# A change to a kernel

A Trainium2 kernel in raw Bass. Each change is traced through the code before it is run; then its result is given, and at the end why.

## The kernel

This version passes the check below. Parts that the changes do not touch are left out, as marked.

~~~python
from contextlib import ExitStack
import numpy as np
import concourse.bass as bass
from concourse import mybir
ALU = mybir.AluOpType
ACT = mybir.ActivationFunctionType
AX = mybir.AxisListType
F32 = mybir.dt.float32
F16 = mybir.dt.float16
BF16 = mybir.dt.bfloat16
P = 128
S = 100
E = 512
KC = E // P
H = 16
D = 128
HG = 4
NHG = H // HG
GB = 5
X_SCALE = 16.0
W_SCALE = 64.0
V_SCALE = 8.0
F = 1408
FC = F // P
NE = 8
R = 16
L = 128
CD = E // H
# ... lines 29 to 34 stand in the diff
    assert nb * S % n == 0
    return n, nb * S // n
class Tile:
    def __init__(self, count, hg, t, tm, ahead):
        self.count, self.hg, self.t, self.tm, self.ahead = count, hg, t, tm, ahead
        self.cols = slice(t * tm, (t + 1) * tm)
def first_tiles(nb, count, ahead):
    nt, tm = tiles_of(nb)
    return [Tile(count + t, 0, t, tm, ahead) for t in range(nt)]
def attention_plan(nb, nxt):
    nt, tm = tiles_of(nb)
    steps = NHG * nb
    proj, turn, wo = ([[] for _ in range(steps)] for _ in range(3))
    for hg in range(NHG):
# ... lines 49 to 52 left out
        for tile in tiles:
            at = hg * nb + (tile.t if nb > nt else 0)
            proj[at].append(tile)
            turn[at + (nb > nt)].append(tile)
        for t in range(nt):
            last = -(-(t + 1) * tm // S) - 1
            wo[min(hg * nb + last + 1, steps - 1)].append(hg * nt + t)
    return proj, turn, wo
def decoder_layer(nc, x, wq, wk, wv, wo, q_scale, k_scale, ctxT_in, cwq, cwkv_in, cwo, wg, wu, wd,
                  ag, au, ad, bg, bu, bd, wr, x1, out):
    NB = x.shape[0] // S
    FULL, REST = NB // GB, NB % GB
    NT, TM = tiles_of(GB)
    GS = GB * S
    with ExitStack() as ctx:
        def sb(name, shape, dt):
            return ctx.enter_context(nc.sbuf_tensor(name, shape, dt))
        def sem(name):
            return ctx.enter_context(nc.semaphore(name))
        mem = sb("mem", [P, MEM], F32)
        class Cut:
            def __init__(self, at):
                self.at = at
            def __call__(self, shape, dt=F32):
                n = int(np.prod(shape))
                words = n if dt == F32 else (n + 1) // 2
                ap = mem[:, self.at:self.at + words]
                self.at += words
                assert self.at <= MEM, self.at
                if dt != F32:
                    ap = ap.bitcast(dt)
                names = "abcd"[:len(shape)]
                sizes = {k: v for k, v in zip(names, shape)}
                return ap.rearrange(f"p ({' '.join(names)}) -> p {' '.join(names)}", **sizes)
        cut = Cut(0)
        ident = cut([P])
        ident16 = cut([P], BF16)
        mask = cut([HG, S], BF16)
        half = cut([16])
        one = cut([1])
# ... lines 93 to 109 stand in the diff
        v = cut([2, HG * D])
        qk = cut([2, 2 * HG, D])
        sq = cut([2 * HG, D])
        probs = cut([2, HG, S])
        pT = cut([HG, S])
        bst = cut([NT, 6])
        mv = cut([NT, 2])
        var = cut([NT])
        rstd = cut([NT])
# ... lines 119 to 123 left out
        rden = cut([HG])
        cut = Cut(phase_start)
# ... lines 126 to 148 stand in the diff
        coT_hi, coT_lo = cut([KC, GS], F16), cut([KC, GS], F16)
        nrm = Cut(cut.at)([NT, E])
        qpT = cut([KC, GS])
        ckT = cut([KC, GS])
        cv = cut([GB, E])
# ... lines 154 to 158 left out
        cut = Cut(shared_end)
# ... lines 160 to 172 left out
        ps = ctx.enter_context(nc.psum_tensor("ps", [P, 8, 512], F32))
# ... lines 174 to 186 left out
        N_STEP, N_QK = NHG * GB, NHG * NT
# ... lines 188 to 199 left out
        for nb in (GB, REST):
# ... lines 201 to 203 left out
        def out_tiles_at(b, nb, last_nb):
            done = [sum(map(sum, OUT_AT[nb][:n])) // (FC + 1) for n in (max(b - 1, 0), b)]
            return range(*done) if last_nb else range(0)
        QP_BANKS = (0, 1, 4, 5)
        def early_tiles(nb):
            nt, tm = tiles_of(nb)
# ... lines 210 to 222 stand in the diff
            return ap if len(ap.shape) == 2 else ap.rearrange("p a b -> p (a b)")
        def add_pieces(hi, lo, src, chunks, width):
            step = max(1, 2048 // width)
            src = src.rearrange("(c p) n -> p c n", p=P)
            for a in range(0, chunks, step):
# ... lines 228 to 250 stand in the diff
                nt, tm = tiles_of(nb)
                return dram[bass.ds(t0, nt * tm), :].rearrange("(t p) e -> p t e", p=tm)
# ... lines 253 to 258 stand in the diff
                ahead = rows_of(x[GS:, :], t0, nxt) if nxt else None
# ... lines 260 to 265 stand in the diff
                sp.wait_ge(s["x1"], g * 16 + 16)
                if nxt:
                    load(xres, ahead, nxt, "xres")
            load(xin, rows_of(x, 0, GB), GB, "xin")
# ... lines 270 to 280 stand in the diff
                stage, slot, _ = stage_of(n)
                sp.dma_start(stage, src).then_inc(s[f"wld{slot}"], 16)
# ... lines 283 to 302 stand in the diff
                b0 = sp.snap(g * GB) if nxt == GB else g * GB
                if nxt:
                    ahead, keys = rows_of(x1[GS:, :], t0, nxt), keys_of(b0, nxt, GB)
                    sp.wait_ge(c["v"], g * GB + nb)
                    load_keys(keys, nxt)
                    sp.wait_ge(c["moved"], g + 1)
                    sp.wait_ge(c["yn"], g * 2 * NT + 2 * nt)
                    load_rows(yn, ahead, nxt, "yn_in")
                    sp.wait_ge(c["lnT"], (g + 1) * 2 * NT + tiles_of(nxt)[0])
                    load_rows(yn, ahead, nxt, "y")
# ... lines 313 to 321 stand in the diff
            sp.wait_ge(c["out"], 16 * (FULL + (REST > 0)))
        @block.gpsimd
        def _(pool):
# ... lines 325 to 327 left out
            pool.affine_select(out=ident[:, :], in_=ident[:, :], compare_op=ALU.not_equal, fill=1.0,
                               base=0, pattern=[[-1, P]], channel_multiplier=1).then_inc(s["ident"], 1)
# ... lines 330 to 357 left out
            def group(g, nb, nxt):
                proj, _, _ = attention_plan(nb, nxt)
# ... lines 360 to 400 left out
            def cross_attention(g, nb, last_nb):
                nt, tm = tiles_of(nb)
                for b in range(nb):
                    for i in range(4):
                        pool.wait_ge(c["rden"], g * 4 * GB + 4 * b + i + 1)
                        pool.tensor_tensor(cprobs[0:S, i, :, :], cprobs[0:S, i, :, :],
                                           crden[0:S, i, :].unsqueeze(2).to_broadcast([S, HG, S]),
                                           ALU.mult).then_inc(c["norm"], 1)
# ... lines 409 to 413 left out
                pool.tensor_tensor(y[0:tm, 0:nt, :], yn[0:tm, 0:nt, :],
                                   one[0:tm, :].unsqueeze(2).to_broadcast([tm, nt, E]),
                                   ALU.mult).then_inc(c["moved"], 1)
# ... lines 417 to 420 left out
        def _(act):
            def split_hi(first, last):
# ... lines 423 to 432 stand in the diff
                               ps_T[:, t % 2, 0:KC * tm].rearrange("p (c t) -> p c t", c=KC),
                               ACT.Copy).then_inc(s["xhi"], 1)
            def take_raw(b_qk, tile):
                u, tm = tile.count, tile.tm
                src = ps_qk[0:tm, :, :].rearrange("p a (h d) -> p (a h) d", d=D)
# ... lines 438 to 440 left out
                act.activation(sq[0:tm, :, :], src, ACT.Square).then_inc(s["sq"], 1)
                if u >= 2:
                    act.wait_ge(s["qkT"], b_qk + u - 1)
                act.activation(qk[0:tm, u % 2, :, :], src, ACT.Copy).then_inc(s["raw"], 1)
            def take_qT(b_qk, tile):
                act.wait_ge(s["qkT"], b_qk + tile.count + 1)
                act.activation(qkT[:, 0, :, tile.cols],
                               ps_T[:, 0, 0:HG * tile.tm].rearrange("p (h t) -> p h t", h=HG),
                               ACT.Copy, scale=qks[:, 2:3]).then_inc(s["qTe"], 1)
# ... lines 450 to 453 left out
            def take_v(b_step, n):
# ... lines 455 to 457 left out
                act.activation(v[0:S, n % 2, :], ps_vw[0:S, :], ACT.Copy,
                               scale=V_SCALE / (X_SCALE * W_SCALE)).then_inc(s["ve"], 1)
            def group(g, nb, nxt):
                proj, turn, _ = attention_plan(nb, nxt)
                b_step, b_qk, steps = g * N_STEP, g * N_QK, NHG * nb
                for n in range(steps):
# ... lines 464 to 467 left out
                    act.activation(pT[0:S, :, :], ps_pT[0:S, 0:HG * S].rearrange(
                        "p (h t) -> p h t", h=HG), ACT.Copy).then_inc(s["pTe"], 1)
# ... lines 470 to 485 stand in the diff
            tiles = first_tiles(GB, 0, True)
            for tile in tiles:
# ... lines 488 to 491 left out
            take_qT(0, tiles[-1])
            exponentials(0, 0)
# ... lines 494 to 503 stand in the diff
                               ps[:, bank, 0:KC * tm].rearrange("p (c t) -> p c t", c=KC),
                               ACT.Copy).then_inc(c["lnhi"], 1)
            def cross_attention(g, nb, last_nb):
                nt, tm = tiles_of(nb)
# ... lines 508 to 510 left out
                for b in range(nb):
                    act.wait_ge(c["v"], g * GB + b + 1)
                    act.activation(cv[0:S, b, :], ps[0:S, 2 + b % 2, :], ACT.Copy,
                                   scale=CV_SCALE).then_inc(c["ve"], 1)
                if last_nb:
                    act.wait_ge(c["dsum"], g)
                    act.activation(d_hi[:, 0:last_nb * S], tmp[:, 0, 0:last_nb * S],
                                   ACT.Copy).then_inc(c["dhi"], 1)
                for m in range(KC):
                    act.wait_ge(c["qp"], g * KC + m + 1)
                    act.activation(qpT[:, m, 0:gs], ps[:, QP_BANKS[m], 0:gs], ACT.Copy,
                                   scale=float(CD) ** -0.5 / (X_SCALE * W_SCALE)
                                   ).then_inc(c["qpe"], 1)
                for b in range(nb + 1):
                    for i in range(4):
                        if b:
# ... lines 527 to 530 left out
                            act.activation(cpT[0:S, r % 2, :, :],
                                           ps[0:S, 4 + i % 2, 0:HG * S].rearrange(
                                               "p (h t) -> p h t", h=HG),
                                           ACT.Copy).then_inc(c["pTe"], 1)
                        if b < nb:
# ... lines 536 to 541 stand in the diff
                                       ps[:, 6, 0:KC * S].rearrange("p (c t) -> p c t", c=KC),
                                       ACT.Copy).then_inc(c["ohi"], 1)
                for t in range(nt):
                    row_hi(g * 2 * NT + nt, t, tm, t)
            def layer(g, nb, nxt):
# ... lines 547 to 551 left out
                for k in range(4):
                    act.wait_ge(c["mT"], g * 4 + k + 1)
                    act.activation(msk[:, k, 0:gs], ps[:, 2 + k % 2, 0:gs],
                                   ACT.Copy).then_inc(c["mTe"], 1)
                for i in range(4):
                    act.wait_ge(c["am"], g * 4 + i + 1)
                    act.activation(am_hi[:, i, 0:gs], tmp[:, i, 0:gs], ACT.Copy).then_inc(c["ahi"], 1)
# ... lines 559 to 564 left out
                for j in range(FC):
# ... lines 566 to 571 left out
                    act.activation(gate[:, 0, 0:gs], ps[:, 0, 0:gs], ACT.Silu,
                                   scale=1 / (X_SCALE * W_SCALE)).then_inc(c["sg0"], 1)
# ... lines 574 to 579 left out
                    act.activation(ub[:, 0:gs], ps[:, 1, 0:gs], ACT.Copy,
                                   scale=H_SCALE / (X_SCALE * W_SCALE)).then_inc(c["ub"], 1)
                    half_h(0, j)
                    for i in (1, 2):
                        act.wait_ge(c["gs"], g * 2 * FC + 2 * j + i)
                        act.activation(gate[:, i, 0:gs], gate[:, i, 0:gs], ACT.Silu,
                                       scale=1 / (X_SCALE * W_SCALE)).then_inc(c["sgs"], 1)
# ... lines 587 to 590 left out
                else:
                    act.wait_ge(c["dsum"], g + 1)
                    act.activation(d_hi[:, 0:gs], tmp[:, 0, 0:gs], ACT.Copy).then_inc(c["dhi"], 1)
# ... lines 594 to 596 left out
        def _(dve):
            def split_lo(first, last):
                for n in range(first, last):
                    dve.wait_ge(s["whi"], n + 1)
# ... lines 601 to 606 stand in the diff
                for t in range(nt):
                    dve.bn_stats(bst[0:tm, t, :], xin[0:tm, t, :]).then_inc(s["bst"], 1)
                dve.wait_ge(s["bst"], g * NT + nt)
                dve.memset(var[0:tm, 0:nt], 0.0)
                for t in range(nt):
                    dve.bn_aggr(mv[0:tm, t, :], bst[0:tm, t, :]).then_inc(s["mv"], 1)
                dve.wait_ge(s["mv"], g * NT + nt)
                dve.tensor_scalar(var[0:tm, 0:nt], mv[0:tm, 0:nt, 1], 1e-5, 1 / X_SCALE ** 2, ALU.add,
                                  ALU.mult).then_inc(s["var"], 1)
            def ln_rows(g, nb):
                nt, tm = tiles_of(nb)
                dve.wait_ge(s["rstd"], g + 1)
                for t in range(nt):
                    dve.tensor_scalar(xin[0:tm, t, :], xin[0:tm, t, :], mv[0:tm, t, 0:1],
                                      rstd[0:tm, t:t + 1], ALU.subtract,
                                      ALU.mult).then_inc(s["xn"], 1)
# ... lines 623 to 628 left out
            def next_rows(b_t, nb):
                cols = slice(0, nb * S)
                dve.wait_ge(s["xlo"], b_t + tiles_of(nb)[0])
                dve.tensor_copy(xT_hi[:, :, cols], xTn_hi[:, :, cols]).then_inc(s["xTc"], 1)
                dve.tensor_copy(xT_lo[:, :, cols], xTn_lo[:, :, cols]).then_inc(s["xTc"], 1)
# ... lines 634 to 653 left out
            def subtract_max(b_step, n):
# ... lines 655 to 660 left out
                dve.tensor_tensor(probs[0:S, n % 2, :, :], sc,
                                  mx[0:S, :].unsqueeze(2).to_broadcast([S, HG, S]),
                                  ALU.subtract).then_inc(s["sub"], 1)
            def inverse_sum(b_step, n):
                dve.wait_ge(s["exp"], b_step + n + 1)
                dve.tensor_reduce(den[0:S, :], probs[0:S, n % 2, :, :], AX.X,
                                  ALU.add).then_inc(s["den"], 1)
# ... lines 668 to 671 left out
            def add_wo(b_qk, w, t, tm):
                dve.wait_ge(s["w"], b_qk + w + 1)
                if w:
                    dve.wait_ge(s["add"], b_qk + w)
# ... lines 676 to 681 stand in the diff
                b_step, b_qk, steps = g * N_STEP, g * N_QK, NHG * nb
                for n in range(steps):
                    for w in (wo_at[n - 1] if n else []):
                        if w == 0:
                            dve.wait_ge(s["xres"], g * 16 + 16)
# ... lines 687 to 689 left out
                    ready = proj[n - 1] if n and nb > nt else []
                    for tile in ready:
                        mean_square(b_qk, tile)
                    if n + 1 < steps or nxt:
# ... lines 694 to 705 stand in the diff
                            scale_qk(b_qk, tile)
                    if nxt and n == STATS_AT:
# ... lines 708 to 712 left out
                        next_rows(g * NT + NT, nxt)
                    for tile in turn[n]:
# ... lines 715 to 720 stand in the diff
            ln_rows(0, GB)
            for t in range(NT):
# ... lines 723 to 725 left out
            dve.tensor_tensor(qks[:, 2:3], qks[:, 0:1], qks[:, 1:2], ALU.mult).then_inc(s["qks"], 1)
# ... lines 727 to 734 left out
            take_kT(0, tiles[-1])
            subtract_max(0, 0)
# ... lines 737 to 776 stand in the diff
                dve.wait_ge(c["yp"], g * NT + t + 1)
                dve.scalar_tensor_tensor(out=y[0:tm, t, :], in0=ps[0:tm, 7, :],
                                         scalar=1 / (H_SCALE * W_SCALE), in1=y[0:tm, t, :],
                                         op0=ALU.mult, op1=ALU.add).then_inc(c["add"], 1)
            def sum_down(g, gs):
                dve.wait_ge(c["ad"], g * FC + FC)
                for i in range(2):
                    dve.scalar_tensor_tensor(out=tmp[:, i, 0:gs], in0=ps[:, 6 + i, 0:gs],
                                             scalar=LORA / W_SCALE, in1=msk[:, 2 + i, 0:gs],
                                             op0=ALU.mult, op1=ALU.mult).then_inc(c["dt"], 1)
                dve.wait_ge(c["dt"], g * 2 + 2)
                dve.tensor_tensor(tmp[:, 0, 0:gs], tmp[:, 0, 0:gs], tmp[:, 1, 0:gs],
                                  ALU.add).then_inc(c["dsum"], 1)
                dve.wait_ge(c["dhi"], g + 1)
                dve.tensor_tensor(d_lo[:, 0:gs], tmp[:, 0, 0:gs], d_hi[:, 0:gs],
                                  ALU.subtract).then_inc(c["dlo"], 1)
            def cross_attention(g, nb, last_nb):
# ... lines 794 to 828 left out
                def add_residual(t):
                    dve.wait_ge(c["w"], g * NT + t + 1)
                    dve.scalar_tensor_tensor(out=yn[0:tm, t, :], in0=ps[0:tm, t, :],
                                             scalar=1 / (CV_SCALE * W_SCALE), in1=yn[0:tm, t, :],
                                             op0=ALU.mult, op1=ALU.add).then_inc(c["x2"], 1)
# ... lines 834 to 838 left out
                for b in range(nb + 1):
                    for t in out_tiles_at(b, nb, last_nb):
                        add_out(g - 1, t, tiles_of(last_nb)[1])
                    if b < nb:
                        for i in range(4):
                            shift_scores(b, i)
# ... lines 845 to 850 stand in the diff
                            add_residual(t)
                            if k == 1:
# ... lines 853 to 870 left out
            def layer(g, nb, nxt):
# ... lines 872 to 917 left out
                def lo_h(i, j):
                    dve.wait_ge(c["hhi"], g * 3 * FC + 3 * j + i + 1)
                    hi = hb_hi[:, j, 0:gs] if i == 0 else hs_hi[:, i - 1, 0:gs]
                    lo = hb_lo[:, j, 0:gs] if i == 0 else hs_lo[:, i - 1, 0:gs]
                    dve.tensor_tensor(lo, hh[:, i, 0:gs], hi, ALU.subtract).then_inc(c["hlo"], 1)
                for j in range(FC):
# ... lines 924 to 926 left out
                    for i in (1, 2):
# ... lines 928 to 934 left out
                        dve.scalar_tensor_tensor(out=up[:, i - 1, 0:gs], in0=ps[:, 2 * i + 1, 0:gs],
                                                 scalar=H_SCALE / (X_SCALE * W_SCALE),
                                                 in1=ub[:, 0:gs], op0=ALU.mult,
                                                 op1=ALU.add).then_inc(c["us"], 1)
# ... lines 939 to 947 left out
                    cross_attention(g + 1, nxt, nb)
                else:
# ... lines 950 to 957 stand in the diff
        def _(pe):
            pe.wait_ge(s["ident"], 1)
            def three(out_ap, pairs, first=True):
                mm = None
                for i, (ah, al, bh, bl) in enumerate(pairs):
# ... lines 963 to 966 left out
            def turn_rows(b_t, t, tm, b_qk=0, turned=0):
# ... lines 968 to 973 left out
                for c_ in range(KC):
                    mm = pe.transpose(ps_T[:, t % 2, c_ * tm:(c_ + 1) * tm],
                                      xin[0:tm, t, c_ * P:(c_ + 1) * P], ident[0:tm, 0:tm])
                mm.then_inc(s["lnT"], 1)
# ... lines 978 to 984 stand in the diff
                    pe.wait_ge(s["raw"], b_qk + u)
# ... lines 986 to 992 stand in the diff
                pe.wait_ge(s["qkn"], b_qk + u + 1)
                if u:
# ... lines 995 to 1009 left out
                                   qkT[:, 1, h, b * S:(b + 1) * S], start=True, stop=True)
                mm.then_inc(s["s"], 1)
# ... lines 1012 to 1019 stand in the diff
                proj, turn, wo_at = attention_plan(nb, nxt)
                b_step, b_qk, steps = g * N_STEP, g * N_QK, NHG * nb
# ... lines 1022 to 1032 left out
                for n in range(steps):
                    hg, b = (n + 1) // nb, (n + 1) % nb
                    own = n + 1 < steps
# ... lines 1036 to 1046 left out
                    if own or nxt:
                        pe.wait_ge(s["ve"], b_step + n + 1)
                        if added:
                            pe.wait_ge(s["add"], b_qk + added)
                        if own:
                            project_v(b_step, n + 1, hg, b)
                        else:
                            pe.wait_ge(s["xTc"], g * 2 + 4)
# ... lines 1055 to 1059 left out
                    for h in range(HG):
                        mm = pe.matmul(ps_o[:, h * S:(h + 1) * S],
                                       v[0:S, n % 2, h * D:(h + 1) * D],
                                       pT[0:S, h, :], start=True, stop=True)
# ... lines 1064 to 1070 stand in the diff
                        h_, t = w // nt, w % nt
                        b_last = -(-(t + 1) * tm // S) - 1
                        pe.wait_ge(s["olo"], b_step + h_ * nb + b_last + 1)
                        pe.wait_ge(s["ve"], b_step + n + 1 + (own or nxt > 0))
                        if w:
# ... lines 1076 to 1082 stand in the diff
                        turn_tiles(n)
                if nxt:
                    pe.wait_ge(s["add"], b_qk + NHG * nt)
            for t in range(NT):
                turn_rows(0, t, TM)
            pe.wait_ge(s["wlo"], 2)
# ... lines 1089 to 1094 left out
            scores(0, 0, 0, GB, 0, 0)
            pe.wait_ge(s["xTc"], 2)
            pe.wait_ge(s["wlo"], 3)
# ... lines 1098 to 1104 stand in the diff
            def turn_row(count, src, t, tm, bank):
                pe.wait_ge(c["yn"], count + t + 1)
                for e in range(KC):
                    mm = pe.transpose(ps[:, bank, e * tm:(e + 1) * tm],
                                      src[0:tm, t, e * P:(e + 1) * P], ident[0:tm, 0:tm])
# ... lines 1110 to 1113 left out
            def project_out(g, piece, tm):
# ... lines 1115 to 1118 left out
                elif j == 0:
                    pe.wait_ge(c["add"], g * NT + t)
# ... lines 1121 to 1248 left out
                    pe.wait_ge(c["add"], (g - 1) * NT + tiles_of(last_nb)[0])
            def layer(g, nb, nxt):
# ... lines 1251 to 1284 left out
                else:
                    down_factors(g, gs, FC - 1)
# ... lines 1287 to 1292 stand in the diff
           L0_ffn_Wd, L0_ffn_Wr, L0_ffn_Ag, L0_ffn_Bg, L0_ffn_Au, L0_ffn_Bu, L0_ffn_Ad, L0_ffn_Bd):
    import concourse.bacc as bacc
# ... lines 1295 to 1297 left out
    B = x.shape[0]
# ... lines 1299 to 1323 left out
    args = [nc.dram_tensor(f"in_{n}", a.shape, F32, kind="ExternalInput").ap()
            for n, a in laid.items()]
    args.append(nc.dram_tensor("x1", (B * S, E), F32, kind="Internal").ap())
    args.append(nc.dram_tensor("out", (B * S, E), F32, kind="ExternalOutput").ap())
# ... lines 1328 to 1330 left out
~~~

## The check

Each version is built for the chip and then run in the instruction-level simulator with its race detector on. The run must end, and the outputs must be finite and agree with the reference within bounds. A version can fail by a data race, a semaphore race, a deadlock, NaN or inf, wrong values, a read of memory that it has not written, or a refusal by the build. The simulator fills memory that was never written with NaN and refuses most reads of bytes that still belong to an earlier tile.

## Change 1, to the kernel above

~~~diff
--- before.py
+++ after.py
@@ -29,6 +29,7 @@
 CV_SCALE = 32.0
 H_SCALE = 8.0
 LORA = 2.0
+BLOCK = KC * 4 * HG * D
 MEM = 53200
 def tiles_of(nb):
     n = -(-nb * S // P)
@@ -93,17 +94,20 @@
         qks = cut([4])
         rank = cut([NT, NE])
         phase_start = cut.at
-        wqkv_hi = cut([KC, 3, H * D], F16)
-        wqkv_lo = cut([KC, 3, H * D], F16)
-        stages = Cut(cut.at)([4, KC, 512])
-        wo_hi = cut([H, E], F16)
-        wo_lo = cut([H, E], F16)
+        stages = Cut(cut.at + (NHG - 1) * BLOCK)([4, KC, 512])
+        wqkv_hi, wqkv_lo, wo_hi, wo_lo = ([None] * NHG for _ in range(4))
+        for hg in range(NHG):
+            wqkv_hi[hg], wqkv_lo[hg] = cut([KC, 3, HG * D], F16), cut([KC, 3, HG * D], F16)
+            wo_hi[hg], wo_lo[hg] = cut([HG, E], F16), cut([HG, E], F16)
+            assert cut.at == phase_start + (hg + 1) * BLOCK
+        xres = cut([NT, E])
+        stage_b = Cut(cut.at)([2, 2048])
         xin = cut([NT, E])
-        xres = cut([NT, E])
+        xTn_hi = cut([KC, GS], F16)
+        xTn_lo = cut([KC, GS], F16)
+        cut([48])
         xT_hi = cut([KC, GS], F16)
         xT_lo = cut([KC, GS], F16)
-        xTn_hi = cut([KC, GS], F16)
-        xTn_lo = cut([KC, GS], F16)
         qkT = cut([2, HG, GS + 12])[:, :, :, 0:GS]
         oT_hi = cut([HG, GS], F16)
         oT_lo = cut([HG, GS], F16)
@@ -126,23 +130,27 @@
         cwq_hi, cwq_lo = cut([KC, E], F16), cut([KC, E], F16)
         cwo_hi, cwo_lo = cut([KC, E], F16), cut([KC, E], F16)
         cwkv = cut([2 * E])
-        wg_hi, wg_lo = cut([KC, F], F16), cut([KC, F], F16)
-        wu_hi, wu_lo = cut([KC, F], F16), cut([KC, F], F16)
-        wd_hi, wd_lo = cut([FC, E], F16), cut([FC, E], F16)
+        wr_hi, wr_lo = cut([KC, NE], F16), cut([KC, NE], F16)
         ag_hi, ag_lo = cut([KC, P], F16), cut([KC, P], F16)
         au_hi, au_lo = cut([KC, P], F16), cut([KC, P], F16)
         ad_hi, ad_lo = cut([FC, P], F16), cut([FC, P], F16)
+        block_ends = [(6, cut.at)]
         bg_hi, bg_lo = cut([F], F16), cut([F], F16)
         bu_hi, bu_lo = cut([F], F16), cut([F], F16)
+        wg_hi, wg_lo = cut([KC, F], F16), cut([KC, F], F16)
+        block_ends.append((12, cut.at))
+        wu_hi, wu_lo = cut([KC, F], F16), cut([KC, F], F16)
+        yn = cut([NT, E])
+        ctxT = cut([GS])
+        stats = [cut([NT, 6]), cut([NT, 2]), cut([NT]), cut([NT])]
+        block_ends.append((16, cut.at))
         bd_hi, bd_lo = cut([E], F16), cut([E], F16)
-        wr_hi, wr_lo = cut([KC, NE], F16), cut([KC, NE], F16)
-        stats = [cut([NT, 6]), cut([NT, 2]), cut([NT]), cut([NT])]
+        wd_hi, wd_lo = cut([FC, E], F16), cut([FC, E], F16)
+        block_ends.append((20, cut.at))
+        for k, (_, end) in enumerate(block_ends):
+            assert end <= phase_start + (k + 1) * BLOCK
         y = cut([NT, E])
         yT_hi, yT_lo = cut([KC, GS], F16), cut([KC, GS], F16)
-        part_start = cut.at
-        stage_b = Cut(part_start)([2, 2048])
-        yn = cut([NT, E])
-        ctxT = cut([GS])
         hb_hi, hb_lo = cut([FC, GS], F16), cut([FC, GS], F16)
         d_hi, d_lo = cut([GS], F16), cut([GS], F16)
         shared_end = cut.at
@@ -210,13 +218,15 @@
             return [t for t in range(nt) if -(-(t + 1) * tm // S) <= nb - 1]
         w_src = [w.rearrange("(c p) n -> p c n", p=P) for w in (wq, wk, wv)]
         wo_src = wo.rearrange("(h d) n -> d h n", d=D)
-        PIECES = [(m, hg) for hg in range(NHG) for m in range(3)] + [(3, hg) for hg in range(NHG)]
-        N_QKV = 3 * NHG
+        LAST = NHG - 1
+        PIECES = ([(m, hg) for hg in range(LAST) for m in range(3)]
+                  + [(3, hg) for hg in range(LAST)] + [(m, LAST) for m in range(4)])
+        N_STAGED = 4 * LAST
         SPLIT_AT = (6, 8, 10, 12, 14)
         def stage_of(n):
-            if n < N_QKV:
+            if n < N_STAGED:
                 return stages[:, n % 4, :, :], n % 4, n // 4 + 1
-            k = n - N_QKV
+            k = n - N_STAGED
             return (xin if k % 2 else xres)[:, :, :], 4 + k % 2, k // 2 + 1
         B_PIECES = []
         def flat(ap):
@@ -228,23 +238,28 @@
                 b = min(chunks, a + step)
                 B_PIECES.append((flat(hi)[:, a * width:b * width], flat(lo)[:, a * width:b * width],
                                  src[:, a:b, :], (b - a), width))
-        add_pieces(cwq_hi, cwq_lo, cwq, KC, E)
-        add_pieces(cwo_hi, cwo_lo, cwo, KC, E)
-        add_pieces(wr_hi, wr_lo, wr, KC, NE)
-        add_pieces(ag_hi, ag_lo, ag, KC, P)
-        add_pieces(au_hi, au_lo, au, KC, P)
-        add_pieces(wg_hi, wg_lo, wg, KC, F)
-        add_pieces(wu_hi, wu_lo, wu, KC, F)
-        add_pieces(bg_hi, bg_lo, bg, 1, F)
-        add_pieces(bu_hi, bu_lo, bu, 1, F)
-        add_pieces(ad_hi, ad_lo, ad, FC, P)
-        add_pieces(wd_hi, wd_lo, wd, FC, E)
-        add_pieces(bd_hi, bd_lo, bd, 1, E)
+        for args in ((cwq_hi, cwq_lo, cwq, KC, E), (cwo_hi, cwo_lo, cwo, KC, E),
+                     (wr_hi, wr_lo, wr, KC, NE), (ag_hi, ag_lo, ag, KC, P),
+                     (au_hi, au_lo, au, KC, P), (ad_hi, ad_lo, ad, FC, P),
+                     (bg_hi, bg_lo, bg, 1, F), (bu_hi, bu_lo, bu, 1, F),
+                     (wg_hi, wg_lo, wg, KC, F), (wu_hi, wu_lo, wu, KC, F),
+                     (bd_hi, bd_lo, bd, 1, E), (wd_hi, wd_lo, wd, FC, E)):
+            add_pieces(*args)
+        assert len(B_PIECES) == 20
+        B_FIRST = 6
+        B_IN_A = 15
+        def beside_step(n, nb, place, nxt):
+            k, i = divmod(n - 1, nb)
+            if nxt or n <= nb or i > 1 or (k == 3 and i):
+                return []
+            return [6 * k - 6 + 3 * i + place]
+        def block_of(n):
+            return next(k for k, (pieces, _) in enumerate(block_ends) if n < pieces)
         LINKS = 18
         def piece(m, hg, hi):
             if m < 3:
-                return (wqkv_hi if hi else wqkv_lo)[:, :, m, hg * 512:(hg + 1) * 512]
-            return (wo_hi if hi else wo_lo)[:, hg * HG:(hg + 1) * HG, :]
+                return (wqkv_hi if hi else wqkv_lo)[hg][:, :, m, :]
+            return (wo_hi if hi else wo_lo)[hg][:, :, :]
         @block.sync
         def _(sp):
             def rows_of(dram, t0, nb):
@@ -253,6 +268,28 @@
             def load(buffer, src, nb, signal):
                 nt, tm = tiles_of(nb)
                 sp.dma_start(buffer[0:tm, 0:nt, :], src).then_inc(s[signal], 16)
+            def keys_of(b0, nb, skip=0):
+                return ctxT_in[skip:, :, 0:S][bass.ds(b0, nb), :, :].rearrange("b l k -> l b k")
+            def load_rows(buffer, src, nb, signal):
+                nt, tm = tiles_of(nb)
+                sp.dma_start(buffer[0:tm, 0:nt, :], src).then_inc(c[signal], 16)
+            def load_keys(src, nb):
+                sp.dma_start(ctxT[:, 0:nb * S].rearrange("l (b k) -> l b k", b=nb),
+                             src).then_inc(c["ctx"], 16)
+            def load_pieces(first, last, group_start=0):
+                for n in range(first, last):
+                    _, _, src, chunks, width = B_PIECES[n]
+                    if n >= 2:
+                        sp.wait_ge(c["wlo"], n - 1)
+                    if n == 3:
+                        sp.wait_ge(s["w"], group_start + tiles_of(REST or GB)[0])
+                        sp.dma_start(cwkv[:, :], cwkv_in).then_inc(c["wkv"], 16)
+                    if n == 13:
+                        sp.wait_ge(s["w"], group_start + 3 * tiles_of(REST or GB)[0])
+                        load_rows(yn, rows_of(x1, 0, GB), GB, "yn_in")
+                        load_keys(keys_of(0, GB), GB)
+                    sp.dma_start(stage_b[:, n % 2, 0:chunks * width].rearrange(
+                        "p (c n) -> p c n", c=chunks), src).then_inc(c[f"wld{n % 2}"], 16)
             def group(g, nb, nxt):
                 nt, tm = tiles_of(nb)
                 t0 = sp.snap(g * GS) if nxt == GB else g * GS
@@ -260,6 +297,9 @@
                 if nxt:
                     sp.wait_ge(s["lnT"], g * NT + nt)
                     load(xin, ahead, nxt, "xin")
+                else:
+                    sp.wait_ge(s["xTc"], 2 * g + 2)
+                    load_pieces(0, B_IN_A, g * N_QK)
                 sp.wait_ge(s["add"], g * N_QK + NHG * nt)
                 b0 = sp.snap(g * GB) if nxt == GB else g * GB
                 sp.dma_start(rows_of(x1, b0 * S, nb), xres[0:tm, 0:nt, :]).then_inc(s["x1"], 16)
@@ -270,11 +310,11 @@
             sp.dma_start(qks[:, 0:1], q_scale).then_inc(s["scales"], 16)
             sp.dma_start(qks[:, 1:2], k_scale).then_inc(s["scales"], 16)
             for n, (m, hg) in enumerate(PIECES):
-                if 4 <= n < N_QKV:
+                if 4 <= n < N_STAGED:
                     sp.wait_ge(s["wlo"], n - 3)
-                elif n >= N_QKV + 2:
+                elif n >= N_STAGED + 2:
                     sp.wait_ge(s["wlo"], n - 1)
-                elif n == N_QKV + 1:
+                elif n == N_STAGED + 1:
                     sp.wait_ge(s["lnT"], NT)
                 src = (w_src[m][:, :, hg * 512:(hg + 1) * 512] if m < 3
                        else wo_src[:, hg * HG:(hg + 1) * HG, :])
@@ -283,20 +323,6 @@
             sp.wait_ge(s["wlo"], len(PIECES))
             load(xres, rows_of(x, 0, GB), GB, "xres")
             over_groups(sp, group)
-            sp.dma_start(cwkv[:, :], cwkv_in).then_inc(c["wkv"], 16)
-            for n, (_, _, src, chunks, width) in enumerate(B_PIECES):
-                if n >= 2:
-                    sp.wait_ge(c["wlo"], n - 1)
-                sp.dma_start(stage_b[:, n % 2, 0:chunks * width].rearrange(
-                    "p (c n) -> p c n", c=chunks), src).then_inc(c[f"wld{n % 2}"], 16)
-            def keys_of(b0, nb, skip=0):
-                return ctxT_in[skip:, :, 0:S][bass.ds(b0, nb), :, :].rearrange("b l k -> l b k")
-            def load_rows(buffer, src, nb, signal):
-                nt, tm = tiles_of(nb)
-                sp.dma_start(buffer[0:tm, 0:nt, :], src).then_inc(c[signal], 16)
-            def load_keys(src, nb):
-                sp.dma_start(ctxT[:, 0:nb * S].rearrange("l (b k) -> l b k", b=nb),
-                             src).then_inc(c["ctx"], 16)
             def layer(g, nb, nxt):
                 nt, tm = tiles_of(nb)
                 t0 = sp.snap(g * GS) if nxt == GB else g * GS
@@ -313,9 +339,7 @@
                 sp.wait_ge(c["add"], g * NT + nt)
                 b0 = sp.snap(g * GB) if nxt == GB else g * GB
                 sp.dma_start(rows_of(out, b0 * S, nb), y[0:tm, 0:nt, :]).then_inc(c["out"], 16)
-            sp.wait_ge(c["wlo"], len(B_PIECES))
-            load_rows(yn, rows_of(x1, 0, GB), GB, "yn_in")
-            load_keys(keys_of(0, GB), GB)
+            load_pieces(B_IN_A, len(B_PIECES))
             sp.wait_ge(c["lnT"], NT)
             load_rows(yn, rows_of(x1, 0, GB), GB, "y")
             over_groups(sp, layer)
@@ -423,10 +447,18 @@
                 for n in range(first, last):
                     stage, slot, fills = stage_of(n)
                     act.wait_ge(s[f"wld{slot}"], 16 * fills)
-                    if n == N_QKV:
-                        act.wait_ge(s["wlo"], N_QKV)
+                    if n == N_STAGED:
+                        act.wait_ge(s["wlo"], N_STAGED)
                     act.activation(piece(*PIECES[n], True), stage, ACT.Copy,
                                    scale=W_SCALE).then_inc(s["whi"], 1)
+            def split_b_hi(n):
+                hi, _, _, chunks, width = B_PIECES[n]
+                act.wait_ge(c[f"wld{n % 2}"], 16 * (n // 2 + 1))
+                if n in (0, 6, 12, 16):
+                    act.wait_ge(s["w"], (FULL - (not REST)) * N_QK
+                                + (block_of(n) + 1) * tiles_of(REST or GB)[0])
+                act.activation(hi, stage_b[:, n % 2, 0:chunks * width], ACT.Copy,
+                               scale=W_SCALE).then_inc(c["whi"], 1)
             def rows_hi(b_t, t, tm):
                 act.wait_ge(s["lnT"], b_t + t + 1)
                 act.activation(xTn_hi[:, :, t * tm:(t + 1) * tm],
@@ -470,16 +502,22 @@
                     if n + 1 < steps or nxt:
                         exponentials(b_step, n + 1)
                         take_v(b_step, n + 1)
+                    for n_b in beside_step(n, nb, 0, nxt):
+                        split_b_hi(n_b)
                     act.wait_ge(s["o"], b_step + n + 1)
                     act.activation(oT_hi[:, :, b * S:(b + 1) * S],
                                    ps_o[:, 0:HG * S].rearrange("p (h t) -> p h t", h=HG),
                                    ACT.Copy).then_inc(s["ohi"], 1)
+                    for n_b in beside_step(n, nb, 1, nxt):
+                        split_b_hi(n_b)
                     for tile in proj[n]:
                         take_raw(b_qk, tile)
                     for tile in turn[n]:
                         take_qT(b_qk, tile)
                     for t in turned_at(n, nxt):
                         rows_hi(g * NT + NT, t, tiles_of(nxt)[1])
+                    for n_b in beside_step(n, nb, 2, nxt):
+                        split_b_hi(n_b)
             for t in range(NT):
                 rows_hi(0, t, TM)
             split_hi(0, SPLIT_AT[0])
@@ -494,10 +532,6 @@
             take_v(0, 0)
             split_hi(SPLIT_AT[-1], len(PIECES))
             over_groups(act, group)
-            for n, (hi, _, _, chunks, width) in enumerate(B_PIECES):
-                act.wait_ge(c[f"wld{n % 2}"], 16 * (n // 2 + 1))
-                act.activation(hi, stage_b[:, n % 2, 0:chunks * width], ACT.Copy,
-                               scale=W_SCALE).then_inc(c["whi"], 1)
             def row_hi(count, t, tm, bank):
                 act.wait_ge(c["lnT"], count + t + 1)
                 act.activation(yT_hi[:, :, t * tm:(t + 1) * tm],
@@ -536,6 +570,8 @@
                             act.wait_ge(c["sub"], g * 4 * GB + 4 * b + i + 1)
                             act.activation(cprobs[0:S, i, :, :], cprobs[0:S, i, :, :],
                                            ACT.Exp).then_inc(c["exp"], 1)
+                    if not last_nb and B_IN_A + b < len(B_PIECES):
+                        split_b_hi(B_IN_A + b)
                     if b:
                         act.wait_ge(c["pv"], g * 4 * GB + 4 * b)
                         act.activation(coT_hi[:, :, (b - 1) * S:b * S],
@@ -601,6 +637,12 @@
                     dve.scalar_tensor_tensor(out=piece(*PIECES[n], False), in0=stage_of(n)[0],
                                              scalar=W_SCALE, in1=piece(*PIECES[n], True),
                                              op0=ALU.mult, op1=ALU.subtract).then_inc(s["wlo"], 1)
+            def split_b_lo(n):
+                hi, lo, _, chunks, width = B_PIECES[n]
+                dve.wait_ge(c["whi"], n + 1)
+                dve.scalar_tensor_tensor(out=lo, in0=stage_b[:, n % 2, 0:chunks * width],
+                                         scalar=W_SCALE, in1=hi, op0=ALU.mult,
+                                         op1=ALU.subtract).then_inc(c["wlo"], 1)
             def ln_stats(g, nb):
                 nt, tm = tiles_of(nb)
                 dve.wait_ge(s["xin"], g * 16 + 16)
@@ -676,6 +718,35 @@
                 dve.scalar_tensor_tensor(out=xres[0:tm, t, :], in0=ps_vw[0:tm, :],
                                          scalar=1.0 / (V_SCALE * W_SCALE), in1=xres[0:tm, t, :],
                                          op0=ALU.mult, op1=ALU.add).then_inc(s["add"], 1)
+            def row_stats(count, a, b, tm):
+                bst, mv, var, _ = stats
+                for t in range(a, b):
+                    dve.bn_stats(bst[0:tm, t, :], yn[0:tm, t, :]).then_inc(c["bst"], 1)
+                dve.wait_ge(c["bst"], count + b - a)
+                dve.memset(var[0:tm, a:b], 0.0)
+                for t in range(a, b):
+                    dve.bn_aggr(mv[0:tm, t, :], bst[0:tm, t, :]).then_inc(c["mv"], 1)
+                dve.wait_ge(c["mv"], count + b - a)
+                dve.tensor_scalar(var[0:tm, a:b], mv[0:tm, a:b, 1], 1e-5, 1 / X_SCALE ** 2,
+                                  ALU.add, ALU.mult).then_inc(c["var"], 1)
+            def norm_row(out_rows, t, tm, rstd_count):
+                _, mv, _, rstd = stats
+                dve.wait_ge(c["rstd"], rstd_count)
+                dve.tensor_scalar(out_rows[0:tm, t, :], yn[0:tm, t, :], mv[0:tm, t, 0:1],
+                                  rstd[0:tm, t:t + 1], ALU.subtract, ALU.mult).then_inc(c["yn"], 1)
+            def row_lo(count, t, tm, bank):
+                dve.wait_ge(c["lnhi"], count + t + 1)
+                dve.tensor_tensor(yT_lo[:, :, t * tm:(t + 1) * tm],
+                                  ps[:, bank, 0:KC * tm].rearrange("p (c t) -> p c t", c=KC),
+                                  yT_hi[:, :, t * tm:(t + 1) * tm], ALU.subtract).then_inc(c["lnlo"], 1)
+            def first_stats(g, nb):
+                nt, tm = tiles_of(nb)
+                dve.wait_ge(c["yn_in"], g * 16 + 16)
+                row_stats(g * 2 * NT, 0, nt, tm)
+            def first_rows(g, nb):
+                nt, tm = tiles_of(nb)
+                for t in range(nt):
+                    norm_row(yn, t, tm, g * (NT + 1) + 1)
             def group(g, nb, nxt):
                 nt, tm = tiles_of(nb)
                 proj, turn, wo_at = attention_plan(nb, nxt)
@@ -694,12 +765,16 @@
                         inverse_sum(b_step, n + 1)
                     for tile in ready:
                         scale_qk(b_qk, tile)
+                    for n_b in beside_step(n, nb, 0, nxt):
+                        split_b_lo(n_b)
                     b = n % nb
                     dve.wait_ge(s["ohi"], b_step + n + 1)
                     dve.tensor_tensor(oT_lo[:, :, b * S:(b + 1) * S],
                                       ps_o[:, 0:HG * S].rearrange("p (h t) -> p h t", h=HG),
                                       oT_hi[:, :, b * S:(b + 1) * S],
                                       ALU.subtract).then_inc(s["olo"], 1)
+                    for n_b in beside_step(n, nb, 1, nxt):
+                        split_b_lo(n_b)
                     if nb == nt:
                         for tile in proj[n]:
                             mean_square(b_qk, tile)
@@ -715,6 +790,11 @@
                         take_kT(b_qk, tile)
                     for t in turned_at(n, nxt):
                         rows_lo(g * NT + NT, t, tiles_of(nxt)[1])
+                    for n_b in beside_step(n, nb, 2, nxt):
+                        split_b_lo(n_b)
+                if not nxt:
+                    first_stats(0, GB)
+                    first_rows(0, GB)
                 for w in wo_at[steps - 1]:
                     add_wo(b_qk, w, w % nt, tm)
             ln_stats(0, GB)
@@ -737,40 +817,6 @@
             inverse_sum(0, 0)
             split_lo(SPLIT_AT[-1], len(PIECES))
             over_groups(dve, group)
-            for n, (hi, lo, _, chunks, width) in enumerate(B_PIECES):
-                dve.wait_ge(c["whi"], n + 1)
-                dve.scalar_tensor_tensor(out=lo, in0=stage_b[:, n % 2, 0:chunks * width],
-                                         scalar=W_SCALE, in1=hi, op0=ALU.mult,
-                                         op1=ALU.subtract).then_inc(c["wlo"], 1)
-            def row_stats(count, a, b, tm):
-                bst, mv, var, _ = stats
-                for t in range(a, b):
-                    dve.bn_stats(bst[0:tm, t, :], yn[0:tm, t, :]).then_inc(c["bst"], 1)
-                dve.wait_ge(c["bst"], count + b - a)
-                dve.memset(var[0:tm, a:b], 0.0)
-                for t in range(a, b):
-                    dve.bn_aggr(mv[0:tm, t, :], bst[0:tm, t, :]).then_inc(c["mv"], 1)
-                dve.wait_ge(c["mv"], count + b - a)
-                dve.tensor_scalar(var[0:tm, a:b], mv[0:tm, a:b, 1], 1e-5, 1 / X_SCALE ** 2,
-                                  ALU.add, ALU.mult).then_inc(c["var"], 1)
-            def norm_row(out_rows, t, tm, rstd_count):
-                _, mv, _, rstd = stats
-                dve.wait_ge(c["rstd"], rstd_count)
-                dve.tensor_scalar(out_rows[0:tm, t, :], yn[0:tm, t, :], mv[0:tm, t, 0:1],
-                                  rstd[0:tm, t:t + 1], ALU.subtract, ALU.mult).then_inc(c["yn"], 1)
-            def row_lo(count, t, tm, bank):
-                dve.wait_ge(c["lnhi"], count + t + 1)
-                dve.tensor_tensor(yT_lo[:, :, t * tm:(t + 1) * tm],
-                                  ps[:, bank, 0:KC * tm].rearrange("p (c t) -> p c t", c=KC),
-                                  yT_hi[:, :, t * tm:(t + 1) * tm], ALU.subtract).then_inc(c["lnlo"], 1)
-            def first_stats(g, nb):
-                nt, tm = tiles_of(nb)
-                dve.wait_ge(c["yn_in"], g * 16 + 16)
-                row_stats(g * 2 * NT, 0, nt, tm)
-            def first_rows(g, nb):
-                nt, tm = tiles_of(nb)
-                for t in range(nt):
-                    norm_row(yn, t, tm, g * (NT + 1) + 1)
             def add_out(g, t, tm):
                 if t == 0:
                     dve.wait_ge(c["moved"], g + 1)
@@ -845,6 +891,8 @@
                             if i:
                                 sum_probs(b, i - 1)
                         sum_probs(b, 3)
+                        if not last_nb and B_IN_A + b < len(B_PIECES):
+                            split_b_lo(B_IN_A + b)
                     else:
                         dve.wait_ge(c["y"], g * 16 + 16)
                         for k, t in enumerate(early):
@@ -950,8 +998,6 @@
                     sum_down(g, gs)
                     for t in range(nt):
                         add_out(g, t, tm)
-            first_stats(0, GB)
-            first_rows(0, GB)
             cross_attention(0, GB, 0)
             over_groups(dve, layer)
         @block.tensor
@@ -978,7 +1024,6 @@
             def project_qk(b_qk, b_t, tile):
                 u, tm = tile.count, tile.tm
                 hi, lo = (xTn_hi, xTn_lo) if tile.ahead else (xT_hi, xT_lo)
-                cols = slice(tile.hg * 512, (tile.hg + 1) * 512)
                 if tile.ahead:
                     pe.wait_ge(s["xlo"], b_t + tile.t + 1)
                 if u:
@@ -986,7 +1031,8 @@
                 for m in range(2):
                     mm = three(ps_qk[0:tm, m, :], [
                         (hi[:, e, tile.cols], lo[:, e, tile.cols],
-                         wqkv_hi[:, e, m, cols], wqkv_lo[:, e, m, cols]) for e in range(KC)])
+                         wqkv_hi[tile.hg][:, e, m, :], wqkv_lo[tile.hg][:, e, m, :])
+                        for e in range(KC)])
                 mm.then_inc(s["qkp"], 1)
             def turn_qk(b_qk, tile):
                 u, tm = tile.count, tile.tm
@@ -1012,8 +1058,8 @@
             def project_v(b_step, n, hg, b):
                 three(ps_vw[0:S, :], [
                     (xT_hi[:, e, b * S:(b + 1) * S], xT_lo[:, e, b * S:(b + 1) * S],
-                     wqkv_hi[:, e, 2, hg * 512:(hg + 1) * 512],
-                     wqkv_lo[:, e, 2, hg * 512:(hg + 1) * 512])
+                     wqkv_hi[hg][:, e, 2, :],
+                     wqkv_lo[hg][:, e, 2, :])
                     for e in range(KC)]).then_inc(s["vp"], 1)
             def group(g, nb, nxt):
                 nt, tm = tiles_of(nb)
@@ -1064,7 +1110,7 @@
                     mm.then_inc(s["o"], 1)
                     for tile in proj[n]:
                         project_qk(b_qk, g * NT + NT, tile)
-                    late = nb > nt and not proj[n] and own
+                    late = own and (nb == nt or not proj[n])
                     if not late:
                         turn_tiles(n)
                     for w in wo_at[n]:
@@ -1076,7 +1122,7 @@
                             pe.wait_ge(s["add"], b_qk + w)
                         three(ps_vw[0:tm, :], [
                             (oT_hi[:, h, t * tm:(t + 1) * tm], oT_lo[:, h, t * tm:(t + 1) * tm],
-                             wo_hi[:, h_ * HG + h, :], wo_lo[:, h_ * HG + h, :])
+                             wo_hi[h_][:, h, :], wo_lo[h_][:, h, :])
                             for h in range(HG)]).then_inc(s["w"], 1)
                         added += 1
                     if late:
@@ -1098,7 +1144,7 @@
             project_v(0, 0, 0, 0)
             pe.wait_ge(s["wlo"], len(PIECES))
             over_groups(pe, group)
-            pe.wait_ge(c["wlo"], len(B_PIECES))
+            pe.wait_ge(c["wlo"], B_FIRST)
             pe.wait_ge(c["wkv"], 16)
             pe.wait_ge(c["mask"], 5)
             pe.wait_ge(c["rank"], NE)
@@ -1287,6 +1333,7 @@
                     for piece in range(nt * (FC + 1)):
                         project_out(g, piece, tm)
             cross_attention(0, GB, 0)
+            pe.wait_ge(c["wlo"], len(B_PIECES))
             over_groups(pe, layer)
 def kernel(x, ctx_512, L0_attn_wq, L0_attn_wk, L0_attn_wv, L0_attn_wo, L0_attn_q_scale,
            L0_attn_k_scale, L0_xattn_Wq, L0_xattn_Wkv_expand, L0_xattn_Wout, L0_ffn_Wg, L0_ffn_Wu,
~~~

### Trace

1. Hunks in order.
- Constants: `BLOCK = KC * 4 * HG * D` = 8192 words.
- Phase A memory: the weights become four blocks, `stages` lies over block 3, `xres` moves before `xin`, `stage_b` lies over `xin`, `xTn_hi`, `xTn_lo` and a 48-word pad.
- Phase B memory: weights are reordered with `block_ends`; `yn`, `ctxT` and `stats` move among them; `y` and `yT` follow `wd`.
- `PIECES`, `N_STAGED`, `B_PIECES`, `beside_step`, `block_of`, `piece`: new indices.
- sp: `load_pieces(0, 15, ...)` inside the last group, the other five pieces after it; waits on `xTc`, `w` and `c["wlo"]`.
- act: `split_b_hi` in the last group and in the first `cross_attention`.
- dve: `split_b_lo` likewise; `first_stats` and `first_rows` move before the last `add_wo`.
- pe: per-block weights, a new `late`, first wait `c["wlo"]` 6, second wait 20 before the layers.

2. Sizes of phase A, counted in words from `phase_start`. A block is 2 × 3072 + 2 × 1024 = 8192, so the assertion holds. `stages` is 4 × 4 × 512 = 8192 at 24576, which is exactly block 3. `xres` is 32768 to 34816. `tiles_of(5)` gives 4 tiles of 125 rows, so `xin` is 2048 words, `xTn_hi` and `xTn_lo` are 1000 each, and the pad makes 4096. `stage_b` is therefore 34816 to 38912. Growth is 48 words; the total cannot be formed because lines 119 to 123 are left out.

3. First weight load. Does splitting into block 3 destroy a stage still being read? `N_STAGED` is 12, and pieces 12 to 15 go through `xres` and `xin`. act waits `s["wlo"]` 12 before it writes the first of them, so all `stages` reads have ended. Closed.

4. Phase B layout. cwq 2048, cwo 2048, cwkv 1024, wr 32, ag 512, au 512, ad 1408: end 7584, below 8192. bg and bu add 2816, wg 5632: end 16032, below 16384. wu 5632, `yn` 2048, `ctxT` 500, stats 40: end 24252, below 24576. bd 512, wd 5632: end 30396, below 32768. Piece counts are 6, then 1+1+4 = 12, then 16, then 1+3 = 20, so the assertion on 20 holds. After this, `y` is 30396 to 32444, `yT_hi` is 32444 to 33444, `yT_lo` is 33444 to 34444. `hb` is 34444 to 39944. So `yT` lies over `xres` and `hb` lies over `stage_b`. Both need an ordering, taken below.

5. Blocks overwritten during the last group. Pieces 0, 6, 12 and 16 wait for `s["w"]` of `b_qk + (block + 1) * nt`. The Trainium skill's TensorE page states that matmuls start and complete in program order, so the last output product of head group k also ends its earlier weight reads. Piece 12 starts at 16032, inside block 1, but waits for block 2. Piece 16 starts in block 2 and waits for block 3. Closed.

6. Trips of `beside_step`. For a last group of `nb` = 2, n = 3 gives pieces 0, 1, 2; n = 4 gives 3, 4, 5; n = 5 and 6 give 6 to 11; n = 7 gives 12, 13, 14. Fifteen pieces in order, the number sp loads. A remainder of one sequence would break the list, but the batch size is not printed. Can act at n = 3 hang on `w` ≥ b_qk + 2? PE issues that product at step 2, needing `olo` of step 1 and `ve` of step 3, both produced by act and DVE by then. For piece 12 at n = 7 the product is at step 6. No cycle there.

7. `late` with `nb == nt`. The output product moves ahead of `turn_tiles`. It waits for `olo` of an earlier step, an earlier `add`, and `ve`, which act gives before `take_raw`. None of these needs the turn of the same step. Closed.

8. First use of `stage_b`. sp waits `xTc` 2g + 2, so both copies out of `xTn` have ended, and through `xlo` and `lnT` so have the transposes of `xin`. The ahead projections by PE also read `xTn`; the lines that tie them to the copies (634 to 653, 708 to 712) are partly left out. This stays unsettled and carries no verdict.

9. `yn` and `ctxT`. At piece 13 sp waits `w` ≥ group_start + 3·nt, then loads into block 2. For a batch of more than one group, group 0's rows in `x1` were already confirmed by `sp.wait_ge(s["x1"], ...)`. `first_stats` waits `yn_in`, so the statistics are covered too.

10. The end of the last group on each engine.
- DVE runs `first_stats(0, GB)` and `first_rows(0, GB)`, incrementing `c["yn"]` to 4, and only afterwards `for w in wo_at[steps - 1]: add_wo(...)`, which writes `xres`.
- PE has no `s["add"]` wait at the end, since `if nxt:` guards it. Its last product waits only for the add before it.
- PE then waits `c["wlo"]` 6, `wkv`, `mask` and `rank`. Six splits finished and `cwkv` was issued in the middle of the group. The removed wait for 20 had been reachable only after DVE had finished the group.
- `turn_row` waits `c["yn"]`, already 4, so PE can transpose at once and raise `c["lnT"]`.
- act `row_hi` waits only `c["lnT"]` and writes `yT_hi[:, :, t * tm:(t + 1) * tm]`.

11. Does that write meet live `xres`? For chunk c the row of `yT_hi` starts at 32444 + 250c. Chunk 1 is 32694 to 32944, chunk 2 is 32944 to 33194, chunk 3 is 33194 to 33444. With `nt` = 2 the store reads `xres` 32768 to 33792, and the last `add_wo` reads and writes 33280 to 33792. Both overlap. With `nt` = 4 the store's read still overlaps.

12. Is there a chain from the store to `row_hi`? sp does `sp.wait_ge(s["add"], ...)`, then the DMA from `xres` to `x1`, then the wait on `s["x1"]`. The first signals sp sends afterwards are pieces 15 to 19 and `y`. act consumes piece 15 inside its loop over `b`, after `act.wait_ge(c["qp"], ...)`, hence after the first rows. PE's wait for 20 comes after `cross_attention(0, GB, 0)`. Through `c["yn"]` no chain can exist either, since DVE raises it before the adds that the store waits for. DVE's `row_lo` into `yT_lo`, 33444 to 34444, also meets the DMA read up to 33792. Lines 508 to 510 and PE's first lines in `cross_attention` are left out, yet no printed line supplies an edge from `s["x1"]`.

13. Remaining places. `hb` over `stage_b` is closed by PE's `c["wlo"]` 20 before the layers. `y` over block 3 is loaded after sp's waits on `add` and `x1`. The last `add_wo` also reads `ps_vw` while PE may start transposing into other banks; the bank numbers are left out, so a collision there is only possible.

14. Weighing. The blocks, piece order and staging close. The forecast fault is the first cross-attention transposes landing in `yT`, which now lies over `xres`, while the last residual add and the DMA that stores `xres` to `x1` are not ordered before them. That is a data race on SBUF; stored rows could also be wrong, but the detector should meet the unordered access first.

Verdict before the run: it fails with a data race (chance of passing: 13 in 100).

### Result

The version failed with a data race.

~~~text
PsumBankConflict: PSUM bank conflict (core 0): DVE READ(ps) and the earlier PE WRITE(ps) both use PSUM bank 4, partitions 0-31, and nothing orders them: the earlier instruction is PE instruction #7763 and engine DVE is only synchronized with PE instructions through #7752.
Prior Instruction I-10463 :  PE Matmult out=[dt.float32@ps_set+2048:[[4096, 128], [1, 500]]] in=[dt.float32@mem_set+24157:[[53200, 128], [1, 500]], dt.float32@mem_set+4797:[[53200, 128], [1, 128]]] start_tensor_calc=True stop_tensor_calc=True tile_size=(128, 128) tile_position=(0, 0)  update:S[c_ck]++1
Current Instruction I-4835 : DVE TensorScalarPtr wait:S[s_add]>=103 out=[dt.float32@mem_set+33725:[[53200, 100], [1, 512]]] in=[dt.float32@ps_set+2048:[[4096, 100], [1, 512]], 0.001953125, dt.float32@mem_set+33725:[[53200, 100], [1, 512]]] op0=AluOpType.mult reverse0=False op1=AluOpType.add reverse1=False apply_transpose=False is_tensor_scalar_addr=False is_scalar_tensor_tensor=True is_tensor_tensor_scan=False negate_second_output=False  update:S[s_add]++1
~~~

## Trying a fix

Steps 10 and 13 found it: no end wait on PE. PE's `c_ck` matmul writes 2048 / 512 = bank 4 while the last `add_wo` (`s_add` 103 = 6 × 16 + 7) reads `ps_vw` there. Steps 11 and 12 add the store; one `x1` wait covers both.

~~~diff
--- before.py
+++ after.py
@@ -1130,4 +1130,6 @@
                 if nxt:
                     pe.wait_ge(s["add"], b_qk + NHG * nt)
+                else:
+                    pe.wait_ge(s["x1"], g * 16 + 16)
             for t in range(NT):
                 turn_rows(0, t, TM)
~~~

The sync engine issues the store after every `s["add"]`, so its completion puts the last bank read and the `xres` read before PE's phase B writes; `row_hi` and `row_lo` follow through `lnT` and `lnhi`. No cycle shows: what the last adds need of PE is already issued. The later pieces 15 to 19 and the new overlaps of phase B, partly in left-out lines, have not yet run and carry the risk. Chance of passing: 80 in 100.

The patched version passed the check.

The pass confirms that the new order suffices for the check; the patched version was not run on a chip. It cures the bank fault and also orders the `xres` store before `yT`, an overlap that no run tested alone. It gives up PE's phase B work beside the store: of what the wait orders, the `c_ck` matmuls need only the adds. Waiting for `s["add"]` on PE and `s["x1"]` in act before `row_hi` should keep that by the printed lines, but no run tried it.

## Why change 1 failed

A count lowered to match its own data must not lose an order that it also supplied and that nothing else supplies. Before the change, all 20 `c["wlo"]` increments stood behind DVE's whole group, so PE's wait for them covered the last `add_wo`. Six increments come mid-group and cover none of it.

A chip could be harmed: the Trainium skill's PSUM page says a TensorE write colliding with a VectorE read raises `PSUM_COLLISION` and gives wrong data; an earlier write would replace the product before the add.

The trace in hindsight. The forecast was right that a data race fails it, but a different pair came first: it named `yT` over `xres` in SBUF, while the message names a PSUM bank. Step 10 decided it, finding that PE no longer waits for the last adds.

Step 13 named the read of `ps_vw` and called a collision possible, but looked only at PE "transposing into other banks": the unordered write is a matmul that updates `c_ck`, in the bank of `ps_vw` itself. Step 13 is false in "`y` over block 3 is loaded": the DMA that signals `y` fills `yn`, and the buffer `y` is written by Pool's `tensor_tensor` that signals `moved`. Step 14 is false in "the detector should meet the unordered access first", said of `yT`; the PSUM pair was met first.

The sums in steps 2, 4 and 11 recount correctly. Steps 8, 12 and 13 rested partly on left-out lines. PE's last product waits for every add but the last, so the reported read is the last add; its wait of 103 implies six full groups and a remainder of two, which closes step 6's remainder doubt. No run reported the `yT` overlap; the patched version keeps it and orders it.

To carry over. When work moves into an earlier phase and a later wait is lowered to match, list what the old count also ordered, here the last DVE read of a PSUM bank, and check the next phase's first accesses, here PE's writes to that bank, against each entry.
